# A change to a kernel

A Trainium2 kernel in raw Bass. Each change is traced through the code before it is run; then its result is given, and at the end why.

## The inputs

The reference program's inputs, by name, type and shape:

~~~text
x: float32 [256, 512]
src: int32 [8192]
dst: int32 [8192]
edge_attr_512: float32 [8192, 512]
node_vec1: float32 [256, 1]
L0_gnn_gcn_W: float32 [7, 512, 512]
L0_gnn_gcn_b: float32 [7, 512]
L0_gnn_norm_g: float32 [7, 512]
L0_gnn_norm_b: float32 [7, 512]
L0_gnn_vn_emb: float32 [512]
L0_gnn_vn_W1: float32 [6, 512, 512]
L0_gnn_vn_b1: float32 [6, 512]
L0_gnn_vn_g: float32 [6, 512]
L0_gnn_vn_beta: float32 [6, 512]
L0_gnn_vn_W2: float32 [6, 512, 512]
L0_gnn_vn_b2: float32 [6, 512]
L1_gnn_f_w1: float32 [64, 16]
L1_gnn_f_b1: float32 [16]
L1_gnn_f_w2: float32 [16, 16]
L1_gnn_f_b2: float32 [16]
L1_gnn_s1_w: float32 [4, 16, 512]
L1_gnn_s1_b: float32 [4, 512]
L1_gnn_b1_w: float32 [4, 16, 512]
L1_gnn_b1_b: float32 [4, 512]
L1_gnn_wq: float32 [4, 512, 512]
L1_gnn_bq: float32 [4, 512]
L1_gnn_wk: float32 [4, 512, 512]
L1_gnn_bk: float32 [4, 512]
L1_gnn_wv: float32 [4, 512, 512]
L1_gnn_bv: float32 [4, 512]
L1_gnn_wo: float32 [4, 512, 512]
L1_gnn_bo: float32 [4, 512]
L1_gnn_s2_w: float32 [4, 16, 512]
L1_gnn_s2_b: float32 [4, 512]
L1_gnn_b2_w: float32 [4, 16, 512]
L1_gnn_b2_b: float32 [4, 512]
L1_gnn_m_w1: float32 [4, 512, 512]
L1_gnn_m_b1: float32 [4, 512]
L1_gnn_m_w2: float32 [4, 512, 512]
L1_gnn_m_b2: float32 [4, 512]
L2_gnn_wc: float32 [512, 512]
L2_gnn_wn: float32 [512, 512]
L2_gnn_bias: float32 [512]
L3_gnn_path_coeffs: float32 [64]
L3_gnn_path_indices: int32 [64, 3]
~~~

## The kernel

This version passes the check below. Parts that the changes do not touch are left out, as marked.

~~~python
from contextlib import ExitStack
import concourse.bass as bass
import concourse.mybir as mybir
import numpy as np
F32 = mybir.dt.float32
BF16 = mybir.dt.bfloat16
I32 = mybir.dt.int32
ALU = mybir.AluOpType
ACT = mybir.ActivationFunctionType
AX = mybir.AxisListType
P = 128
N = 256
NT = N // P
D = 512
CT = D // P
E = 8192
ET = E // P
LAYERS = 7
BLOCKS = 4
HEADS = 4
DH = D // HEADS
NF = 32
NC = 16
SEGS, EXT, PATHS = 16, 32, 64
GROUPS = 4
TG = -(-ET // GROUPS)
SIZES = [min(TG, ET - g * TG) for g in range(GROUPS)]
RING = 4
EDGE_AT = [0, 3, 0, 3]
SOURCE_AT = [1, 4, 2, 1]
SUM_AT = [2, 1, 4, 2]
ZERO_CUT = (2, 8)
HOT = 8
BY_ACT = 3
LN_EPS = 1e-5
MSG_EPS = 1e-7
AHEAD = 2
CONSTS = 17
MASKED = -1e30
TINY = 1e-30
DEN_SCALE = float(2.0 ** 40)
DEN_SHIFT = float(40 * np.log(2.0))
DEN_TINY = float(2.0 ** -60)
TWO_PI = 2 * np.pi
PI_A = 6.28125
PI_B = float(np.floor((TWO_PI - PI_A) * 2 ** 24) / 2 ** 24)
PI_C = float(TWO_PI - PI_A - PI_B)
ROUND = 12582912.0
PI_CLIP = 3.1415925
COL_A = [("norm_g", LAYERS), ("norm_b", LAYERS), ("vn_emb", 1), ("vn_g", LAYERS - 1), ("vn_beta", LAYERS - 1)]
COL_B = [("vn_b1", LAYERS - 1), ("vn_b2", LAYERS - 1), ("bq", BLOCKS), ("bk", BLOCKS), ("m_b1", BLOCKS)]
def column_table():
    at, col = {}, 0
    for name, n in COL_A + COL_B:
        at[name] = col
        col += CT * n
    return at, CT * sum(n for _, n in COL_A), CT * sum(n for _, n in COL_B)
# ... lines 58 to 62 left out
    def __init__(self, eng, sem):
        self.eng, self.sem, self.base, self.n = eng, sem, 0, 0
    def link(self, ins):
        self.mark(ins)
        self.await_marked()
    def mark(self, ins):
        self.n += 1
        ins.then_inc(self.sem, 1)
    def await_marked(self):
        self.eng.wait_ge(self.sem, self.base + self.n)
    def enter(self, it, per):
        self.outer, self.start, self.per = self.base, self.base + self.n, per
        self.base, self.n = it * per + self.start, 0
    def leave(self, times):
        assert self.n == self.per, self.n
        self.base, self.n = self.start, self.per * times
def gnn_stack_kernel(nc, A, out):
    COL, NCOL_A, NCOL_B = column_table()
    ctx = ExitStack()
    with ctx:
        def sb(name, shape, dt=F32):
            return ctx.enter_context(nc.sbuf_tensor(name, shape, dt))
        def sem(name):
            return ctx.enter_context(nc.semaphore(name))
        PS = ctx.enter_context(nc.psum_tensor("PS", [P, 8, 512], F32))
        def chunks(bank):
            return PS[:, bank:bank + 2, :].rearrange("p b (c n) -> p (b c) n", n=N)
        GW = TG * D
        big = sb("big", [P, 5 * GW])
        part = [big[:, i * GW:(i + 1) * GW].rearrange("p (j d) -> p j d", j=TG) for i in range(5)]
        assert 6 * CT * D <= 2 * GW and 10 * 1024 <= 2 * GW
        W = big[:, GW:GW + 6 * CT * D]
        wbuf = [W[:, i * CT * D:(i + 1) * CT * D].rearrange("p (c n) -> p c n", c=CT) for i in range(6)]
        R = big[:, 3 * GW:3 * GW + 10 * 1024]
        spare = big[:, 3 * GW + 10 * 1024:5 * GW]
        def region(k, n=1):
            return R[:, 1024 * k:1024 * (k + n)]
        def as_c(ap):
            return ap.rearrange("p (c n) -> p c n", c=CT)
        def as_t(ap):
            return ap.rearrange("p (t n) -> p t n", t=NT)
        x = sb("x", [P, NT, D])
        h = sb("h", [P, NT, D])
        xn = sb("xn", [P, NT, D])
# ... lines 107 to 123 left out
        tail = sb("tail", [P, 8 * D])
        brow = tail[:, 0:4 * D]
        tabw = tail[0:NC + 1, 4 * D:8 * D].rearrange("q (i k d) -> q i k d", i=2, k=2)
        prod = tail[:, 0:RING * TG * EXT].rearrange("p (r j u) -> p r j u", r=RING, u=EXT)
        assert RING * TG * EXT <= 4 * D
        hotd = xn[:, :, :].rearrange("p t (i n) -> p (t i) n", n=N)
        dst_i = region(2)[:, 0:ET].bitcast(I32)
        src_i = sb("src_i", [P, ET], I32)
        src_f, src_n = (region(2)[:, i * ET:(i + 1) * ET] for i in (2, 3))
        dst_f = sb("dst_f", [P, ET])
        dst_n = sb("dst_n", [P, ET])
        iota_f = sb("iota_f", [P, N])
# ... lines 136 to 150 left out
        zero, ln_tiny, den_shift, one, ln_eps = (consts[:, i:i + 1] for i in range(5))
# ... lines 152 to 187 left out
        path = sb("path", [1, (PATHS + AHEAD) * 4], I32)
        path_raw = sb("path_raw", [1, PATHS * 3], I32)
        coef = sb("coef", [P, PATHS])
# ... lines 191 to 194 left out
        x2_in = [sem(f"x2_in{g}") for g in range(GROUPS)]
# ... lines 196 to 198 left out
        zeroed, consts_set, edges_f, hot_ready, src_squared, src_hot, hot_used, cnt_set, cntT_done = map(
            sem, ["zeroed", "consts_set", "edges_f", "hot_ready", "src_squared", "src_hot", "hot_used", "cnt_set",
                  "cntT_done"])
# ... lines 202 to 221 left out
        beta_done, beta_ready, alpha_done, gamma_done = map(sem, ["beta_done", "beta_ready", "alpha_done", "gamma_done"])
        h_ready, hot_squared, hotd_ready, acc_zero, path_step, tile_summed, final = map(
            sem, ["h_ready", "hot_squared", "hotd_ready", "acc_zero", "path_step", "tile_summed", "final"])
        h_rows = nc.dram_tensor("h_rows", (N, D), F32, kind="Internal").ap()
        block = ctx.enter_context(nc.Block())
        def halves(bank):
            return PS[:, bank, :].rearrange("p (t d) -> p t d", t=NT)
        def bias_of(i):
            k = min(i, 3)
            return brow[:, k * D:(k + 1) * D]
        def rows(ap):
            return ap.rearrange("(c p) n -> p c n", p=P)
        def one_row(ap):
            return ap.rearrange("(a n) -> a n", a=1)
        def nodes(ap):
            return ap.rearrange("(t p) d -> p t d", p=P)
        @block.sync
        def _(sp):
            def load_w(i, weight, bias):
                sp.dma_start(wbuf[i], rows(weight)).then_inc(w_in[i], 16)
                if bias is not None:
                    sp.dma_start(bias_of(i), spread(one_row(bias))).then_inc(w_in[i], 16)
            def spread(row):
                return row.to_broadcast([P, D])
            def load_tab(i, b):
                ws, bs, wb, bb = [("s1_w", "s1_b", "b1_w", "b1_b"), ("s2_w", "s2_b", "b2_w", "b2_b")][i]
                sp.dma_start(tabw[0:NC, i, 0, :], A["L1_gnn_" + ws][b, :, :]).then_inc(tabw_in[i], 16)
                sp.dma_start(tabw[0:NC, i, 1, :], A["L1_gnn_" + wb][b, :, :]).then_inc(tabw_in[i], 16)
                sp.dma_start(tabw[NC:NC + 1, i, 0, :], A["L1_gnn_" + bs][bass.ds(b, 1), :]).then_inc(tabw_in[i], 16)
                sp.dma_start(tabw[NC:NC + 1, i, 1, :], A["L1_gnn_" + bb][bass.ds(b, 1), :]).then_inc(tabw_in[i], 16)
# ... lines 252 to 259 left out
            for tile, names in ((par_a, COL_A), (par_b, COL_B)):
                r = 0
                for name, n in names:
                    full = ("L1_gnn_" if name in ("bq", "bk", "m_b1") else "L0_gnn_") + name
                    a = A[full]
                    a = a.rearrange("(c p) -> c p", p=P) if n == 1 else a.rearrange("l (c p) -> (l c) p", p=P)
                    sp.dma_start(tile[r:r + CT * n, :], a).then_inc(par_in, 16)
                    r += CT * n
            sp.dma_start(path_raw[:], A["L3_gnn_path_indices"].rearrange("(a k) c -> a (k c)", a=1)).then_inc(path_in, 16)
            sp.dma_start(coef[:], one_row(A["L3_gnn_path_coeffs"]).to_broadcast([P, PATHS])).then_inc(path_in, 16)
            load_w(0, A["L0_gnn_gcn_W"][0], A["L0_gnn_gcn_b"][0])
            load_w(1, A["L0_gnn_vn_W1"][0], None)
            load_w(2, A["L0_gnn_vn_W2"][0], None)
            for k, name in enumerate(("norm_g", "norm_b")):
                sp.dma_start(gb[:, k, :], A["L0_gnn_" + name][LAYERS - 1:LAYERS, :].to_broadcast([P, D])).then_inc(gb_in, 16)
            load_w(5, A["L1_gnn_wv"][0], A["L1_gnn_bv"][0])
            load_tab(0, 0)
            load_tab(1, 0)
            def edge_group(g):
                rows_of = A["edge_attr_512"].rearrange("(p t) d -> p t d", t=ET)
                sp.dma_start(part[EDGE_AT[g]][:, 0:SIZES[g], :], rows_of[:, g * TG:g * TG + SIZES[g], :]).then_inc(x2_in[g], 16)
            edge_group(0)
            def conv_weights(l):
                sp.wait_ge(conv_done, l * 2)
                sp.wait_ge(bias_added, l)
                sp.dma_start(wbuf[0], rows(A["L0_gnn_gcn_W"][bass.ds(l, 1)].rearrange("a k n -> (a k) n"))).then_inc(w_in[0], 16)
                sp.dma_start(bias_of(0), spread(A["L0_gnn_gcn_b"][bass.ds(l, 1), :])).then_inc(w_in[0], 16)
            with sp.Fori(1, LAYERS - 1) as l:
                conv_weights(l)
                sp.wait_ge(w1_turned, l * CT)
                sp.dma_start(wbuf[1], rows(A["L0_gnn_vn_W1"][bass.ds(l, 1)].rearrange("a k n -> (a k) n"))).then_inc(w_in[1], 16)
                sp.wait_ge(w2_turned, l * CT)
                sp.dma_start(wbuf[2], rows(A["L0_gnn_vn_W2"][bass.ds(l, 1)].rearrange("a k n -> (a k) n"))).then_inc(w_in[2], 16)
            conv_weights(LAYERS - 1)
            sp.wait_ge(w1_turned, (LAYERS - 1) * CT)
# ... lines 295 to 304 left out
            def w_at(name, b):
                return rows(A["L1_gnn_" + name][bass.ds(b, 1)].rearrange("a k n -> (a k) n"))
            with sp.Fori(0, BLOCKS - 1) as b:
# ... lines 308 to 315 left out
                sp.wait_ge(v_ready, b * 2 + 2)
                sp.dma_start(bias_of(5), spread(A["L1_gnn_bv"][bass.ds(b + 1, 1), :])).then_inc(w_in[5], 16)
                sp.wait_ge(tab_done, b * 8 + 8)
                load_tab(1, b + 1)
                sp.wait_ge(proj_done, b * 2 + 2)
                sp.dma_start(wbuf[0], w_at("wo", b + 1)).then_inc(w_in[0], 16)
                sp.wait_ge(bias_added, b * 2 + (LAYERS + 1))
                sp.dma_start(bias_of(0), spread(A["L1_gnn_bo"][bass.ds(b + 1, 1), :])).then_inc(w_in[0], 16)
                sp.wait_ge(up_done, b * 2 + 2)
                sp.dma_start(wbuf[1], w_at("m_w1", b + 1)).then_inc(w_in[1], 16)
                sp.wait_ge(down_done, b * 2 + 2)
                sp.dma_start(wbuf[2], w_at("m_w2", b + 1)).then_inc(w_in[2], 16)
                sp.wait_ge(bias_added, b * 2 + (LAYERS + 2))
                sp.dma_start(bias_of(2), spread(A["L1_gnn_m_b2"][bass.ds(b + 1, 1), :])).then_inc(w_in[2], 16)
            sp.wait_ge(q_done, 2 * BLOCKS)
            load_w(3, A["L2_gnn_wn"], None)
# ... lines 332 to 336 left out
                sp.dma_start(nodes(h_rows)[:, t, :], h[:, t, :]).then_inc(h_kept, 16)
            edge_group(1)
            for g in range(2, GROUPS):
                sp.wait_ge(path_step, (g - 1) * 2 * PATHS)
                edge_group(g)
            sp.wait_ge(final, 1)
            sp.dma_start(nodes(out)[:, 0, :], x[:, 0, :]).then_inc(out_done, 16)
# ... lines 344 to 347 left out
        def _(pool):
            pool.memset(ident[:], 0.0).then_inc(zeroed, 1)
            pool.memset(ones[:], 1.0).then_inc(consts_set, 1)
            pool.memset(consts[:, 0:1], 0.0).then_inc(consts_set, 1)
            pool.memset(consts[:, 1:2], DEN_TINY).then_inc(consts_set, 1)
            pool.memset(consts[:, 2:3], DEN_SHIFT).then_inc(consts_set, 1)
            pool.memset(one, 1.0).then_inc(consts_set, 1)
            pool.memset(ln_eps, LN_EPS).then_inc(consts_set, 1)
            pool.memset(condT[:], 1.0).then_inc(consts_set, 1)
            pool.iota(iota_f[:], pattern=[[1, N]], base=0, channel_multiplier=0,
                      allow_small_or_imprecise_dtypes=True).then_inc(consts_set, 1)
            pool.iota(iota_b[:], pattern=[[1, N]], base=0, channel_multiplier=0,
                      allow_small_or_imprecise_dtypes=True).then_inc(consts_set, 1)
            pool.iota(iota_p[:], pattern=[[P, NT]], base=0, channel_multiplier=1,
                      allow_small_or_imprecise_dtypes=True).then_inc(consts_set, 1)
            for k in range(2):
                half = slice(NF * k, NF * (k + 1))
                pool.wait_ge(consts_set, 10 + 3 * k)
                pool.iota(freq_i[half, :], pattern=[[0, 1]], base=1, channel_multiplier=1).then_inc(consts_set, 1)
                pool.memset(freq[half, 1:2], 0.25 * k).then_inc(consts_set, 1)
                pool.memset(freq[half, 2:3], float(np.pi / 2) * k).then_inc(consts_set, 1)
            pool.wait_ge(zeroed, 1)
            pool.wait_ge(consts_set, CONSTS - 1)
            pool.affine_select(out=ident[:], in_=ident[:], compare_op=ALU.not_equal, fill=1.0, base=0,
                               pattern=[[-1, P]], channel_multiplier=1).then_inc(consts_set, 1)
            steps = Steps(pool, pool_step)
            link = steps.link
            pool.wait_ge(consts_set, CONSTS)
            pool.wait_ge(noise_in, 16 * 5)
            link(pool.tensor_scalar(freq[:, 0:1], freq_i[:], float(np.float32(TWO_PI / 16)), None, ALU.mult))
            link(pool.tensor_scalar(emb, emb, freq[:, 0:1], None, ALU.mult))
            link(pool.tensor_scalar(turns, emb, float(1 / TWO_PI), freq[:, 1:2], ALU.mult, ALU.add))
            link(pool.tensor_scalar(turns, turns, ROUND, None, ALU.add))
            link(pool.tensor_scalar(turns, turns, -ROUND, None, ALU.add))
            for third in (PI_A, PI_B, PI_C):
                link(pool.tensor_scalar(turn_part, turns, third, None, ALU.mult))
                link(pool.tensor_tensor(emb, emb, turn_part, ALU.subtract))
            link(pool.tensor_scalar(turns, emb, freq[:, 2:3], PI_CLIP, ALU.add, ALU.min))
            pool.tensor_scalar(turns, turns, -PI_CLIP, None, ALU.max).then_inc(angle_set, 1)
            def zero_sums(g):
                pool.memset(part[SUM_AT[g]][:, ZERO_CUT[1]:SIZES[g], :], 0.0).then_inc(acc_zero, 1)
            def fetch_sources(g):
                for j in range(SIZES[g]):
                    tile = g * TG + j
                    pool.indirect_dma_start(out=part[SOURCE_AT[g]][:, j, :], out_offset=None, in_=h_rows,
                                            in_offset=bass.IndirectOffsetOnAxis(ap=src_i[:, tile:tile + 1], axis=0)
                                            ).then_inc(x1_in[g], 16)
            pool.wait_ge(alpha_done, 2)
            pool.wait_ge(beta_done, 2)
            zero_sums(0)
            pool.wait_ge(edges_in, 32)
            pool.wait_ge(h_kept, 16 * NT)
            fetch_sources(0)
            fetch_sources(1)
            for g in range(1, GROUPS):
                pool.wait_ge(path_step, g * 2 * PATHS)
                zero_sums(g)
                if g + 1 < GROUPS:
                    pool.wait_ge(tile_summed, g * TG)
                    fetch_sources(g + 1)
        @block.scalar
        def _(act):
            steps = Steps(act, act_step)
            def rsqrt_estimate(n):
                act.wait_ge(ln_var, n + 1)
                steps.link(act.activation(lnv[:], mv[:, :, 1], ACT.Ln, bias=ln_eps))
                act.activation(est[:], lnv[:], ACT.Exp, bias=zero, scale=-0.5).then_inc(ln_est, 1)
            def turned(tr):
                for b in range(2):
                    act.wait_ge(tr_done, tr * 2 + (b + 1))
                    yield b
            def hot_turn(i, first):
                for k in range(HOT - BY_ACT, HOT):
                    if not first:
                        act.wait_ge(hot_used, i * HOT + (k + 1 - HOT))
                    act.activation(hot_s[:, k, :], iota_f[:], ACT.Square,
                                   bias=src_n[:, bass.ds(i * HOT + k, 1)]).then_inc(src_squared, 1)
                for k in range(HOT - BY_ACT, HOT):
                    n = k + 1 - (HOT - BY_ACT)
                    act.wait_ge(src_squared, i * BY_ACT + n)
                    act.activation(hot_s[:, k, :], hot_s[:, k, :], ACT.Relu, bias=one, scale=-1.0).then_inc(src_hot, 1)
            act.preload_act_table_set("natural_log_exp_and_others")
            act.wait_ge(consts_set, CONSTS)
# ... lines 431 to 439 left out
            def turned_weights(l, wT, banks, turned_w, wT_set, outs):
                for o in outs:
                    act.wait_ge(turned_w, l * CT + (o + 1 - CT))
                    act.activation(wT[:, o, :], PS[:, banks[o], :], ACT.Copy).then_inc(wT_set, 1)
# ... lines 444 to 482 left out
            def table(k, part):
                for t in range(NT):
                    act.wait_ge(tab_done, k * 4 + (2 * part + t + 1))
                    act.activation(tab[:, part, t, :], PS[:, 4 + 2 * part + t, :], ACT.Identity,
                                   bias=zero if part else one).then_inc(tab_ready, 1)
            def y_turned(k):
                for b in turned(k + TR_BLOCK):
                    act.activation(hT[:, 2 * b:2 * b + 2, :], chunks(0)[:, 2 * b:2 * b + 2, :], ACT.Copy).then_inc(yT_ready, 1)
            with act.Fori(0, BLOCKS) as b:
# ... lines 492 to 506 left out
                for i in range(2):
                    act.wait_ge(pT_done, b * 4 + (2 * i + 1))
                    act.activation(probT[:, 0, 2 * i:2 * i + 2, :], chunks(4)[:, 2 * i:2 * i + 2, :],
                                   ACT.Copy).then_inc(pT_act, 1)
                for i in range(2):
                    act.wait_ge(o_done, b * 2 + (i + 1))
                    act.activation(oT[:, 2 * i:2 * i + 2, :], chunks(0)[:, 2 * i:2 * i + 2, :], ACT.Copy).then_inc(o_ready, 1)
                table(b * 2 + 1, 0)
                rsqrt_estimate(b * 2 + (LN_BLOCK + 1))
                table(b * 2 + 1, 1)
                y_turned(b * 2 + 1)
                for c in range(CT):
                    act.wait_ge(up_done, b * 2 + (c // 2 + 1))
                    act.activation(mT[:, c, :], chunks(2)[:, c, :], ACT.Relu,
                                   bias=cols[:, bass.ds(b * CT + (COL["m_b1"] + c), 1)]).then_inc(up_ready, 1)
            steps.leave(BLOCKS)
            rsqrt_estimate(LN_L2)
            for b in turned(TR_L2):
                act.activation(hT[:, 2 * b:2 * b + 2, :], chunks(0)[:, 2 * b:2 * b + 2, :], ACT.Relu, bias=zero).then_inc(yT_ready, 1)
            for t in range(NT):
                act.wait_ge(beta_done, t + 1)
                act.activation(v[:, t, :], PS[:, 2 + t, :], ACT.Copy).then_inc(beta_ready, 1)
            rsqrt_estimate(LN_L3)
            def hot(tile, u, count):
                act.activation(hotd[:, u, :], iota_f[:], ACT.Square, bias=dst_n[:, bass.ds(tile, 1)]).then_inc(hot_squared, 1)
                act.wait_ge(hot_squared, count)
                act.activation(hotd[:, u, :], hotd[:, u, :], ACT.Relu, bias=one, scale=-1.0).then_inc(hotd_ready, 1)
            def zero_sums(g):
                cut = part[SUM_AT[g]][:, ZERO_CUT[0]:ZERO_CUT[1], :].rearrange("p j d -> p (j d)")
                act.activation(cut, zero.to_broadcast([P, (ZERO_CUT[1] - ZERO_CUT[0]) * D]), ACT.Copy).then_inc(acc_zero, 1)
            act.wait_ge(h_ready, NT)
            zero_sums(0)
            for u in range(RING):
                hot(u, u, u + 1)
            done = 1
            for g in range(GROUPS):
                if g + 1 < GROUPS:
                    act.wait_ge(path_step, (g + 1) * 2 * PATHS)
                    zero_sums(g + 1)
                upto = ((g + 1) * TG - 1) // RING + 1 if g < GROUPS - 1 else ET // RING
                with act.Fori(done, upto) as q:
                    for u in range(RING):
                        act.wait_ge(tile_summed, q * RING + (u + 1 - RING))
                        hot(q * RING + u, u, q * RING + (u + 1))
                done = upto
        @block.tensor
        def _(pe):
            def mm(o, lhsT, rhs, start, stop):
                return pe.matmul(o, lhsT, rhs, start=start, stop=stop)
            with pe.Fori(0, ET // HOT) as i:
                for k in range(HOT):
                    pe.wait_ge(hot_ready, i * (2 * HOT - BY_ACT) + (k + 1 + min(k + 1, HOT - BY_ACT)))
                    if k >= HOT - BY_ACT:
                        pe.wait_ge(src_hot, i * BY_ACT + (k + 1 - (HOT - BY_ACT)))
# ... lines 561 to 563 left out
                    ins.then_inc(hot_used, 1)
            pe.wait_ge(consts_set, CONSTS)
            pe.wait_ge(par_in, 16 * (len(COL_A) + len(COL_B)))
            pe.transpose(PS[:, 0, 0:NCOL_A], par_a, ident[0:NCOL_A, 0:NCOL_A]).then_inc(par_turned, 1)
            pe.transpose(PS[:, 1, 0:NCOL_B], par_b, ident[0:NCOL_B, 0:NCOL_B]).then_inc(par_turned, 1)
# ... lines 569 to 576 left out
            def turn(tr, ready, value):
                for t in range(NT):
                    pe.wait_ge(ready, value + (t + 1))
                    for c in range(CT):
                        ins = pe.transpose(chunks(0)[:, c, t * P:(t + 1) * P], xn[:, t, c * P:(c + 1) * P], ident[:])
                        if t == NT - 1 and c % 2:
                            ins.then_inc(tr_done, 1)
            def dense(bank, inT, i, done, ready, value):
                for t in range(NT):
                    for c in range(CT):
                        if t == 0 and c % 2 == 0 and ready is not None:
                            pe.wait_ge(ready, value + (c // 2 + 1))
                        ins = mm(PS[:, bank + t, :], inT[:, c, t * P:(t + 1) * P], wbuf[i][:, c, :], c == 0, c == CT - 1)
                    ins.then_inc(done, 1)
            def dense_T(bank, i, inT, done, ready, value):
                for o in range(CT):
                    for c in range(CT):
                        if o == 0 and c % 2 == 0 and ready is not None:
                            pe.wait_ge(ready, value + (c // 2 + 1))
                        ins = mm(chunks(bank)[:, o, :], wbuf[i][:, c, o * P:(o + 1) * P], inT[:, c, :], c == 0, c == CT - 1)
                    if o % 2:
                        ins.then_inc(done, 1)
            def layer0(l, first):
                def turn_weights(i, banks, done):
                    for o in range(CT):
                        for c in range(CT):
                            ins = pe.transpose(PS[:, banks[o], c * P:(c + 1) * P], wbuf[i][:, c, o * P:(o + 1) * P], ident[:])
                        ins.then_inc(done, 1)
                def spread_column(bank, col, done):
                    for c in range(CT):
                        ins = mm(PS[:, bank, c * P:(c + 1) * P], col[:, c:c + 1].to_broadcast([P, P]), ident[:], True, True)
                    ins.then_inc(done, 1)
# ... lines 609 to 655 left out
            def table(k, i, b):
                pe.wait_ge(tabw_in[i], b * 64 + 64)
                for j in range(4):
                    t = j % 2
                    mm(PS[:, 4 + j, :], condT[:, t * P:(t + 1) * P], tabw[:, i, j // 2, :], True, True).then_inc(tab_done, 1)
# ... lines 661 to 714 left out
                for t in range(NT):
                    ins = mm(PS[:, 6 + s, :], cntT[:, t, s * P:(s + 1) * P], v[:, t, :], t == 0, t == NT - 1)
                ins.then_inc(gamma_done, 1)
            def add_tile(g, j, u):
                pe.wait_ge(hotd_ready, j + (g * TG + 1))
                for t in range(NT):
                    ins = pe.matmul(PS[:, t, :], hotd[:, u, t * P:(t + 1) * P],
                                    part[SUM_AT[g]][:, bass.ds(j, 1), :].rearrange("p a d -> p (a d)"),
                                    start=False, stop=True, skip_group_check=True)
                ins.then_inc(tile_summed, 1)
            def sum_group(g):
                pe.wait_ge(path_step, (g + 1) * 2 * PATHS)
                with pe.Fori(0, SIZES[g] // RING) as q:
                    for u in range(RING):
                        add_tile(g, q * RING + u, (g * TG + u) % RING)
                for j in range(SIZES[g] // RING * RING, SIZES[g]):
                    add_tile(g, j, (g * TG + j) % RING)
            for g in range(GROUPS):
                sum_group(g)
        @block.vector
        def _(dve):
            steps = Steps(dve, dve_step)
            link = steps.link
            carried = []
            def carry():
                carried.append(0)
                dve.memset(idle[0:1, len(carried):len(carried) + 1], 0.0)
            def newton(y, a, w, o, n):
                for c in range(n):
                    ins = dve.scalar_tensor_tensor(out=a[:, c:c + 1], in0=y[:, c:c + 1], scalar=w[:, c:c + 1],
                                                   in1=y[:, c:c + 1], op0=ALU.mult, op1=ALU.mult)
                link(ins)
                link(dve.tensor_scalar(a, a, -0.5, 1.5, ALU.mult, ALU.add))
                link(dve.tensor_tensor(o, y, a, ALU.mult))
            def stats(t, inp):
                return dve.bn_stats(st[:, t, :], inp[:, t, :])
            def variance(n):
                carry()
                for t in range(NT):
                    ins = dve.bn_aggr(mv[:, t, :], st[:, t, :])
                ins.then_inc(ln_var, 1)
                dve.wait_ge(ln_var, n + 1)
                steps.mark(dve.tensor_scalar(var[:], mv[:, :, 1], LN_EPS, None, ALU.add))
            def refine(n):
                steps.await_marked()
                dve.wait_ge(ln_est, n + 1)
                newton(est[:], nwt[:], var[:], rstd[:], NT)
            def take_stats(inp):
                for t in range(NT):
                    ins = stats(t, inp)
                link(ins)
            def layer_norm(n, inp):
                variance(n)
                refine(n)
                for t in range(NT):
                    dve.tensor_scalar(xn[:, t, :], inp[:, t, :], mv[:, t, 0:1], rstd[:, t:t + 1],
                                      ALU.subtract, ALU.mult).then_inc(ln_out, 1)
            def residual(bank, done, value):
                for t in range(NT):
                    dve.wait_ge(done, value + (t + 1))
                    link(dve.tensor_tensor(h[:, t, :], PS[:, bank + t, :], h[:, t, :], ALU.add))
                    ins = stats(t, h)
                link(ins)
            def add_bias(i, to):
                for t in range(NT):
                    ins = dve.tensor_tensor(to[:, t, :], to[:, t, :], bias_of(i), ALU.add)
                ins.then_inc(bias_added, 1)
# ... lines 782 to 790 left out
            def hot(tile, k):
                if k < HOT - BY_ACT:
                    dve.tensor_scalar(hot_s[:, k, :], iota_b[:], src_f[:, bass.ds(tile, 1)], None, ALU.is_equal).then_inc(hot_ready, 1)
                dve.tensor_scalar(hot_d[:, k, :], iota_b[:], dst_f[:, bass.ds(tile, 1)], None, ALU.is_equal).then_inc(hot_ready, 1)
            for k in range(HOT):
                hot(k, k)
            with dve.Fori(1, ET // HOT) as i:
                for k in range(HOT):
                    dve.wait_ge(hot_used, i * HOT + (k + 1 - HOT))
                    hot(i * HOT + k, k)
            dve.wait_ge(hot_used, ET)
            for s in range(NT):
                dve.tensor_copy(cnt[:, s, :], PS[:, 2 + s, 0:N]).then_inc(cnt_set, 1)
# ... lines 804 to 813 left out
            dve.wait_ge(cols_set, 4)
            dve.wait_ge(path_in, 32)
            dve.wait_ge(path_clear, 1)
            table = path[0:1, :].rearrange("a (r k) -> a r k", k=4)
            raw = path_raw[0:1, :].rearrange("a (r k) -> a r k", k=3)
            dve.tensor_scalar(table[:, 0:PATHS, 0:2], raw[:, :, 0:2], EXT, None, ALU.mult)
            link(dve.tensor_scalar(table[:, AHEAD:, 2:3], raw[:, :, 2:3], EXT, None, ALU.mult))
            def vn_product(bank, wT):
                for o in range(CT):
                    ins = dve.tensor_tensor_reduce(out=scrap[:, o, :], in0=PS[:, bank, :], in1=wT[:, o, :], scale=1.0,
                                                   scalar=0.0, op0=ALU.mult, op1=ALU.add, accum_out=vhid[:, o:o + 1])
                link(ins)
            dve.wait_ge(cond_a, 1)
            dve.tensor_scalar(cz, PS[0:NC, 6, 0:N], fb[:, 0:1], None, ALU.add).then_inc(cond_z, 1)
            def layer0(l, first):
                layer_norm(l, x if first else h)
                dve.wait_ge(hT_ready, l * CT + CT)
# ... lines 831 to 834 left out
                    def par(name):
                        return cols[:, bass.ds(l * CT + (COL[name] - CT), CT)]
# ... lines 837 to 928 left out
            def cond_norm(k):
                variance(k + LN_BLOCK)
                for t in range(NT):
                    dve.wait_ge(tab_ready, k * 4 + (t + 1))
                    ins = dve.scalar_tensor_tensor(out=xn[:, t, :], in0=h[:, t, :], scalar=mv[:, t, 0:1],
                                                   in1=tab[:, 0, t, :], op0=ALU.subtract, op1=ALU.mult)
                link(ins)
                refine(k + LN_BLOCK)
                for t in range(NT):
                    dve.wait_ge(tab_ready, k * 4 + (t + 3))
                    dve.scalar_tensor_tensor(out=xn[:, t, :], in0=xn[:, t, :], scalar=rstd[:, t:t + 1],
                                             in1=tab[:, 1, t, :], op0=ALU.mult, op1=ALU.add).then_inc(y_ready, 1)
# ... lines 941 to 1011 left out
            dve.wait_ge(ln_out, OUT_L3 * 2 + 2)
            for t in range(NT):
                dve.tensor_scalar(h[:, t, :], xn[:, t, :], 0.0, None, ALU.max).then_inc(h_ready, 1)
            dve.memset(PS[:, 0:NT, :], 0.0)
            regs = [[dve.alloc_register(f"path{u}_{k}") for k in range(4)] for u in range(RING)]
            for g in range(GROUPS):
                dve.wait_ge(x2_in[g], 16)
                dve.wait_ge(x1_in[g], 16 * SIZES[g])
                n = SIZES[g]
                xs, xe, sums = (part[at[g]][:, 0:n, :] for at in (SOURCE_AT, EDGE_AT, SUM_AT))
                def path_rows(row, lo, n_rows, slot, first_sums=False):
                    dve.load([r for four in regs[0:n_rows] for r in four], path[0:1, bass.ds(row * 4, 4 * n_rows)])
                    for j in range(n_rows):
                        i1, i2, i3 = (dve.snap(r, min_val=0, max_val=(SEGS - 1) * EXT) for r in regs[j][0:3])
                        if j == 0 and first_sums:
                            dve.wait_ge(acc_zero, (g + 1) * 3)
                        if lo + j >= AHEAD:
                            dve.wait_ge(path_step, row * 2 + (g * 2 * PATHS + 2 * j + 1 - 2 * AHEAD))
                            o = sums[:, :, bass.ds(i3, EXT)]
                            dve.tensor_tensor(o, o, prod[:, (slot + j - AHEAD) % RING, 0:n, :], ALU.add).then_inc(path_step, 1)
                        if lo + j < PATHS:
                            dve.scalar_tensor_tensor(
                                out=prod[:, (slot + j) % RING, 0:n, :], in0=xs[:, :, bass.ds(i1, EXT)],
                                scalar=coef[:, bass.ds(row + j, 1)], in1=xe[:, :, bass.ds(i2, EXT)],
                                op0=ALU.mult, op1=ALU.mult).then_inc(path_step, 1)
                path_rows(0, 0, AHEAD, 0)
                dve.memset(part[SUM_AT[g]][:, 0:ZERO_CUT[0], :], 0.0).then_inc(acc_zero, 1)
                path_rows(AHEAD, AHEAD, RING, AHEAD, first_sums=True)
                with dve.Fori(0, PATHS // RING // 2 - 1) as q:
                    for half in range(2):
                        path_rows(q * (2 * RING) + (half * RING + RING + AHEAD), AHEAD, RING, AHEAD)
                last = PATHS - RING + AHEAD
                path_rows(last, last, RING, last % RING)
            for t in range(NT):
                dve.wait_ge(tile_summed, ET)
                dve.tensor_tensor(x[:, t, :], PS[:, t, :], x[:, t, :], ALU.add).then_inc(final, 1)
_OUTS = [((N, D), "float32")]
def kernel(**inputs):
# ... lines 1050 to 1055 left out
    for name in inputs:
        a = _np.ascontiguousarray(inputs[name])
        arrays[f"in_{name}_dram"] = a
        args[name] = nc.dram_tensor(f"in_{name}_dram", a.shape, _mybir.dt.from_np(a.dtype), kind="ExternalInput").ap()
    shape, dtype = _OUTS[0]
    out = nc.dram_tensor("out_0_dram", shape, _mybir.dt.from_np(_np.dtype(dtype)), kind="ExternalOutput").ap()
# ... lines 1062 to 1065 left out
~~~

## The check

Each version is built for the chip and then run in the instruction-level simulator with its race detector on. The run must end, and the outputs must be finite and agree with the reference within bounds. A version can fail by a data race, a semaphore race, a deadlock, NaN or inf, wrong values, a read of memory that it has not written, or a refusal by the build. The simulator fills memory that was never written with NaN and refuses most reads of bytes that still belong to an earlier tile.

## Change 1, to the kernel above

~~~diff
--- before.py
+++ after.py
@@ -22,13 +22,22 @@
 NF = 32
 NC = 16
 SEGS, EXT, PATHS = 16, 32, 64
-GROUPS = 4
-TG = -(-ET // GROUPS)
-SIZES = [min(TG, ET - g * TG) for g in range(GROUPS)]
+SIZES = [10, 14, 14, 14, 12]
+GROUPS = len(SIZES)
+TG = max(SIZES)
+START = [sum(SIZES[:g]) for g in range(GROUPS + 1)]
+assert START[GROUPS] == ET
 RING = 4
-EDGE_AT = [0, 3, 0, 3]
-SOURCE_AT = [1, 4, 2, 1]
-SUM_AT = [2, 1, 4, 2]
+SETS = 5
+SUMMED = PATHS - 4 * SETS
+SUMMED_FIRST = 16
+SUMMED_PER_SET = (SUMMED - SUMMED_FIRST) // (SETS - 1)
+assert SUMMED_FIRST + SUMMED_PER_SET * (SETS - 1) == SUMMED
+STEPS = 2 * SUMMED
+EDGE_AT = [0, 3, 0, 3, 0]
+SOURCE_AT = [1, 4, 2, 1, 4]
+SUM_AT = [2, 1, 4, 2, 1]
+SPREAD_AT = 3
 ZERO_CUT = (2, 8)
 HOT = 8
 BY_ACT = 3
@@ -126,7 +135,19 @@
         tabw = tail[0:NC + 1, 4 * D:8 * D].rearrange("q (i k d) -> q i k d", i=2, k=2)
         prod = tail[:, 0:RING * TG * EXT].rearrange("p (r j u) -> p r j u", r=RING, u=EXT)
         assert RING * TG * EXT <= 4 * D
-        hotd = xn[:, :, :].rearrange("p t (i n) -> p (t i) n", n=N)
+        assert RING * TG * EXT + TG * P <= 8 * D
+        prods = [tail[:, RING * TG * EXT:RING * TG * EXT + TG * P].rearrange("p (j q) -> p j q", q=P), sb("prods1", [P, TG, P])]
+        hotd_xn = xn[:, :, :].rearrange("p t (i n) -> p (t i) n", n=N)
+        hotd_more = sb("hotd_more", [P, TG - 4, N])
+        def hotd(j):
+            return hotd_xn[:, j, :] if j < 4 else hotd_more[:, j - 4, :]
+        rows_all = spare[:, N:N + 3 * PATHS].bitcast(I32)
+        lane = sb("lane", [P, 1])
+        negcol = sb("negcol", [P, 2, SETS])
+        setcoef = sb("setcoef", [P, SETS])
+        place = part[SPREAD_AT].rearrange("p j d -> p (j d)")
+        spread_rows = place[:, 0:SETS * D].rearrange("p (s h n) -> p s h n", s=SETS, n=N)
+        set_sums = place[:, SETS * D:SETS * D + SETS * N].rearrange("p (s n) -> p s n", s=SETS)
         dst_i = region(2)[:, 0:ET].bitcast(I32)
         src_i = sb("src_i", [P, ET], I32)
         src_f, src_n = (region(2)[:, i * ET:(i + 1) * ET] for i in (2, 3))
@@ -222,6 +243,8 @@
         beta_done, beta_ready, alpha_done, gamma_done = map(sem, ["beta_done", "beta_ready", "alpha_done", "gamma_done"])
         h_ready, hot_squared, hotd_ready, acc_zero, path_step, tile_summed, final = map(
             sem, ["h_ready", "hot_squared", "hotd_ready", "acc_zero", "path_step", "tile_summed", "final"])
+        segment_in, lanes_set, negcol_set, set_ready, set_used, place_squared, place_ready, sums_out = map(
+            sem, ["segment_in", "lanes_set", "negcol_set", "set_ready", "set_used", "place_squared", "place_ready", "sums_out"])
         h_rows = nc.dram_tensor("h_rows", (N, D), F32, kind="Internal").ap()
         block = ctx.enter_context(nc.Block())
         def halves(bank):
@@ -277,8 +300,10 @@
             load_tab(1, 0)
             def edge_group(g):
                 rows_of = A["edge_attr_512"].rearrange("(p t) d -> p t d", t=ET)
-                sp.dma_start(part[EDGE_AT[g]][:, 0:SIZES[g], :], rows_of[:, g * TG:g * TG + SIZES[g], :]).then_inc(x2_in[g], 16)
+                sp.dma_start(part[EDGE_AT[g]][:, 0:SIZES[g], :], rows_of[:, START[g]:START[g + 1], :]).then_inc(x2_in[g], 16)
             edge_group(0)
+            sp.dma_start(rows_all, A["L3_gnn_path_indices"].rearrange("(a k) c -> a (k c)", a=1).to_broadcast([P, 3 * PATHS])
+                         ).then_inc(segment_in, 16)
             def conv_weights(l):
                 sp.wait_ge(conv_done, l * 2)
                 sp.wait_ge(bias_added, l)
@@ -337,7 +362,7 @@
                 sp.dma_start(nodes(h_rows)[:, t, :], h[:, t, :]).then_inc(h_kept, 16)
             edge_group(1)
             for g in range(2, GROUPS):
-                sp.wait_ge(path_step, (g - 1) * 2 * PATHS)
+                sp.wait_ge(path_step, (g - 1) * STEPS)
                 edge_group(g)
             sp.wait_ge(final, 1)
             sp.dma_start(nodes(out)[:, 0, :], x[:, 0, :]).then_inc(out_done, 16)
@@ -360,8 +385,15 @@
                       allow_small_or_imprecise_dtypes=True).then_inc(consts_set, 1)
             pool.iota(iota_p[:], pattern=[[P, NT]], base=0, channel_multiplier=1,
                       allow_small_or_imprecise_dtypes=True).then_inc(consts_set, 1)
+            for q in range(4):
+                pool.wait_ge(consts_set, 10)
+                if q:
+                    pool.wait_ge(lanes_set, q)
+                pool.iota(lane[EXT * q:EXT * (q + 1), :], pattern=[[0, 1]], base=0, channel_multiplier=-1,
+                          allow_small_or_imprecise_dtypes=True).then_inc(lanes_set, 1)
             for k in range(2):
                 half = slice(NF * k, NF * (k + 1))
+                pool.wait_ge(lanes_set, 4)
                 pool.wait_ge(consts_set, 10 + 3 * k)
                 pool.iota(freq_i[half, :], pattern=[[0, 1]], base=1, channel_multiplier=1).then_inc(consts_set, 1)
                 pool.memset(freq[half, 1:2], 0.25 * k).then_inc(consts_set, 1)
@@ -388,7 +420,7 @@
                 pool.memset(part[SUM_AT[g]][:, ZERO_CUT[1]:SIZES[g], :], 0.0).then_inc(acc_zero, 1)
             def fetch_sources(g):
                 for j in range(SIZES[g]):
-                    tile = g * TG + j
+                    tile = START[g] + j
                     pool.indirect_dma_start(out=part[SOURCE_AT[g]][:, j, :], out_offset=None, in_=h_rows,
                                             in_offset=bass.IndirectOffsetOnAxis(ap=src_i[:, tile:tile + 1], axis=0)
                                             ).then_inc(x1_in[g], 16)
@@ -400,10 +432,10 @@
             fetch_sources(0)
             fetch_sources(1)
             for g in range(1, GROUPS):
-                pool.wait_ge(path_step, g * 2 * PATHS)
+                pool.wait_ge(path_step, g * STEPS)
                 zero_sums(g)
                 if g + 1 < GROUPS:
-                    pool.wait_ge(tile_summed, g * TG)
+                    pool.wait_ge(tile_summed, START[g])
                     fetch_sources(g + 1)
         @block.scalar
         def _(act):
@@ -527,28 +559,42 @@
                 act.wait_ge(beta_done, t + 1)
                 act.activation(v[:, t, :], PS[:, 2 + t, :], ACT.Copy).then_inc(beta_ready, 1)
             rsqrt_estimate(LN_L3)
-            def hot(tile, u, count):
-                act.activation(hotd[:, u, :], iota_f[:], ACT.Square, bias=dst_n[:, bass.ds(tile, 1)]).then_inc(hot_squared, 1)
-                act.wait_ge(hot_squared, count)
-                act.activation(hotd[:, u, :], hotd[:, u, :], ACT.Relu, bias=one, scale=-1.0).then_inc(hotd_ready, 1)
+            def hot(g, j):
+                tile = START[g] + j
+                act.activation(hotd(j), iota_f[:], ACT.Square, bias=dst_n[:, tile:tile + 1]).then_inc(hot_squared, 1)
+                act.wait_ge(hot_squared, tile + 1)
+                act.activation(hotd(j), hotd(j), ACT.Relu, bias=one, scale=-1.0).then_inc(hotd_ready, 1)
             def zero_sums(g):
                 cut = part[SUM_AT[g]][:, ZERO_CUT[0]:ZERO_CUT[1], :].rearrange("p j d -> p (j d)")
                 act.activation(cut, zero.to_broadcast([P, (ZERO_CUT[1] - ZERO_CUT[0]) * D]), ACT.Copy).then_inc(acc_zero, 1)
+            def place_rows():
+                for s in range(SETS):
+                    for half in range(2):
+                        at = spread_rows[:, s, half, :]
+                        act.activation(at, iota_f[:], ACT.Square, bias=negcol[:, half, s:s + 1]).then_inc(place_squared, 1)
+                        act.wait_ge(place_squared, 2 * s + half + 1)
+                        act.activation(at, at, ACT.Relu, bias=one, scale=-1.0).then_inc(place_ready, 1)
             act.wait_ge(h_ready, NT)
             zero_sums(0)
-            for u in range(RING):
-                hot(u, u, u + 1)
-            done = 1
-            for g in range(GROUPS):
-                if g + 1 < GROUPS:
-                    act.wait_ge(path_step, (g + 1) * 2 * PATHS)
-                    zero_sums(g + 1)
-                upto = ((g + 1) * TG - 1) // RING + 1 if g < GROUPS - 1 else ET // RING
-                with act.Fori(done, upto) as q:
-                    for u in range(RING):
-                        act.wait_ge(tile_summed, q * RING + (u + 1 - RING))
-                        hot(q * RING + u, u, q * RING + (u + 1))
-                done = upto
+            for j in range(SIZES[0]):
+                hot(0, j)
+            for g in range(1, GROUPS):
+                for j in range(SIZES[g - 1], SIZES[g]):
+                    if g > 1:
+                        act.wait_ge(tile_summed, START[g - 1])
+                    hot(g, j)
+                act.wait_ge(path_step, g * STEPS)
+                zero_sums(g)
+                if g == GROUPS - 1:
+                    act.wait_ge(negcol_set, 1)
+                    place_rows()
+                for j in range(min(SIZES[g - 1], SIZES[g])):
+                    act.wait_ge(tile_summed, START[g - 1] + j + 1)
+                    hot(g, j)
+            for s in range(SETS):
+                act.wait_ge(set_used, (GROUPS - 1) * SETS + s + 1)
+                act.activation(set_sums[:, s, :], PS[:, 2 + s // 2, (s % 2) * N:(s % 2 + 1) * N], ACT.Copy,
+                               scale=setcoef[:, s:s + 1]).then_inc(sums_out, 1)
         @block.tensor
         def _(pe):
             def mm(o, lhsT, rhs, start, stop):
@@ -715,22 +761,39 @@
                 for t in range(NT):
                     ins = mm(PS[:, 6 + s, :], cntT[:, t, s * P:(s + 1) * P], v[:, t, :], t == 0, t == NT - 1)
                 ins.then_inc(gamma_done, 1)
-            def add_tile(g, j, u):
-                pe.wait_ge(hotd_ready, j + (g * TG + 1))
-                for t in range(NT):
-                    ins = pe.matmul(PS[:, t, :], hotd[:, u, t * P:(t + 1) * P],
-                                    part[SUM_AT[g]][:, bass.ds(j, 1), :].rearrange("p a d -> p (a d)"),
+            def add_tile(g, j):
+                for t in range(NT):
+                    ins = pe.matmul(PS[:, t, :], hotd(j)[:, t * P:(t + 1) * P], part[SUM_AT[g]][:, j, :],
                                     start=False, stop=True, skip_group_check=True)
                 ins.then_inc(tile_summed, 1)
             def sum_group(g):
-                pe.wait_ge(path_step, (g + 1) * 2 * PATHS)
-                with pe.Fori(0, SIZES[g] // RING) as q:
-                    for u in range(RING):
-                        add_tile(g, q * RING + u, (g * TG + u) % RING)
-                for j in range(SIZES[g] // RING * RING, SIZES[g]):
-                    add_tile(g, j, (g * TG + j) % RING)
+                pe.wait_ge(path_step, (g + 1) * STEPS)
+                for j in range(SIZES[g]):
+                    add_tile(g, j)
+            def sum_set(g, s):
+                n = g * SETS + s
+                pe.wait_ge(set_ready, n + 1)
+                for j in range(SIZES[g]):
+                    pe.wait_ge(hotd_ready, START[g] + j + 1)
+                    ins = pe.matmul(PS[:, 2 + s // 2, (s % 2) * N:(s % 2 + 1) * N], prods[n % 2][:, j, :], hotd(j),
+                                    start=False, stop=True, skip_group_check=True)
+                ins.then_inc(set_used, 1)
+            def spread_set(s):
+                pe.wait_ge(place_ready, 2 * SETS)
+                pe.wait_ge(sums_out, s + 1)
+                for t in range(NT):
+                    pe.matmul(PS[:, t, :], set_sums[:, s, t * P:(t + 1) * P],
+                              spread_rows[:, s, :, :].rearrange("p h n -> p (h n)"),
+                              start=False, stop=True, skip_group_check=True)
             for g in range(GROUPS):
-                sum_group(g)
+                if g:
+                    sum_group(g - 1)
+                for s in range(SETS):
+                    sum_set(g, s)
+                    if g == GROUPS - 1 and s:
+                        spread_set(s - 1)
+            spread_set(SETS - 1)
+            sum_group(GROUPS - 1)
         @block.vector
         def _(dve):
             steps = Steps(dve, dve_step)
@@ -814,6 +877,17 @@
             dve.wait_ge(cols_set, 4)
             dve.wait_ge(path_in, 32)
             dve.wait_ge(path_clear, 1)
+            dve.wait_ge(lanes_set, 4)
+            dve.wait_ge(segment_in, 16)
+            segment_of = rows_all.rearrange("p (s q c) -> p s q c", q=4, c=3)[:, SUMMED // 4:, :, 2]
+            coef_of = coef[:, SUMMED:].rearrange("p (s q) -> p s q", q=4)
+            for q in range(4):
+                quarter = slice(EXT * q, EXT * (q + 1))
+                dve.tensor_scalar(negcol[quarter, 0, :], segment_of[quarter, :, q], -float(EXT), lane[quarter, 0:1],
+                                  ALU.mult, ALU.add)
+                ins = dve.tensor_copy(setcoef[quarter, :], coef_of[quarter, :, q])
+            link(ins)
+            dve.tensor_scalar(negcol[:, 1, :], negcol[:, 0, :], float(N), None, ALU.add).then_inc(negcol_set, 1)
             table = path[0:1, :].rearrange("a (r k) -> a r k", k=4)
             raw = path_raw[0:1, :].rearrange("a (r k) -> a r k", k=3)
             dve.tensor_scalar(table[:, 0:PATHS, 0:2], raw[:, :, 0:2], EXT, None, ALU.mult)
@@ -1012,36 +1086,47 @@
             dve.wait_ge(ln_out, OUT_L3 * 2 + 2)
             for t in range(NT):
                 dve.tensor_scalar(h[:, t, :], xn[:, t, :], 0.0, None, ALU.max).then_inc(h_ready, 1)
-            dve.memset(PS[:, 0:NT, :], 0.0)
+            dve.memset(PS[:, 0:NT + (SETS + 1) // 2, :], 0.0)
             regs = [[dve.alloc_register(f"path{u}_{k}") for k in range(4)] for u in range(RING)]
             for g in range(GROUPS):
                 dve.wait_ge(x2_in[g], 16)
                 dve.wait_ge(x1_in[g], 16 * SIZES[g])
                 n = SIZES[g]
                 xs, xe, sums = (part[at[g]][:, 0:n, :] for at in (SOURCE_AT, EDGE_AT, SUM_AT))
-                def path_rows(row, lo, n_rows, slot, first_sums=False):
-                    dve.load([r for four in regs[0:n_rows] for r in four], path[0:1, bass.ds(row * 4, 4 * n_rows)])
-                    for j in range(n_rows):
-                        i1, i2, i3 = (dve.snap(r, min_val=0, max_val=(SEGS - 1) * EXT) for r in regs[j][0:3])
-                        if j == 0 and first_sums:
-                            dve.wait_ge(acc_zero, (g + 1) * 3)
-                        if lo + j >= AHEAD:
-                            dve.wait_ge(path_step, row * 2 + (g * 2 * PATHS + 2 * j + 1 - 2 * AHEAD))
-                            o = sums[:, :, bass.ds(i3, EXT)]
-                            dve.tensor_tensor(o, o, prod[:, (slot + j - AHEAD) % RING, 0:n, :], ALU.add).then_inc(path_step, 1)
-                        if lo + j < PATHS:
-                            dve.scalar_tensor_tensor(
-                                out=prod[:, (slot + j) % RING, 0:n, :], in0=xs[:, :, bass.ds(i1, EXT)],
-                                scalar=coef[:, bass.ds(row + j, 1)], in1=xe[:, :, bass.ds(i2, EXT)],
-                                op0=ALU.mult, op1=ALU.mult).then_inc(path_step, 1)
-                path_rows(0, 0, AHEAD, 0)
+                def load_rows(row, n_rows):
+                    dve.load([r for four in regs[0:n_rows] for r in four], path[0:1, row * 4:(row + n_rows) * 4])
+                    return [[dve.snap(r, min_val=0, max_val=(SEGS - 1) * EXT) for r in four[0:3]] for four in regs[0:n_rows]]
+                def add_product(row, i3):
+                    dve.wait_ge(path_step, g * STEPS + 2 * row + 1)
+                    o = sums[:, :, bass.ds(i3, EXT)]
+                    dve.tensor_tensor(o, o, prod[:, row % RING, 0:n, :], ALU.add).then_inc(path_step, 1)
+                def summed_rows(lo, hi):
+                    for first in range(lo, hi, 4):
+                        rows_at = load_rows(first, min(4, hi - first))
+                        for row, (i1, i2, i3) in enumerate(rows_at, first):
+                            if row >= AHEAD:
+                                add_product(row - AHEAD, i3)
+                            if row < SUMMED:
+                                dve.scalar_tensor_tensor(
+                                    out=prod[:, row % RING, 0:n, :], in0=xs[:, :, bass.ds(i1, EXT)],
+                                    scalar=coef[:, row:row + 1], in1=xe[:, :, bass.ds(i2, EXT)],
+                                    op0=ALU.mult, op1=ALU.mult).then_inc(path_step, 1)
+                def set_rows(s):
+                    if g * SETS + s >= 2:
+                        dve.wait_ge(set_used, g * SETS + s - 1)
+                    for q, (i1, i2, _) in enumerate(load_rows(SUMMED + 4 * s, 4)):
+                        ins = dve.tensor_tensor(prods[(g * SETS + s) % 2][:, 0:n, q * EXT:(q + 1) * EXT],
+                                                xs[:, :, bass.ds(i1, EXT)], xe[:, :, bass.ds(i2, EXT)], ALU.mult)
+                    ins.then_inc(set_ready, 1)
+                set_rows(0)
                 dve.memset(part[SUM_AT[g]][:, 0:ZERO_CUT[0], :], 0.0).then_inc(acc_zero, 1)
-                path_rows(AHEAD, AHEAD, RING, AHEAD, first_sums=True)
-                with dve.Fori(0, PATHS // RING // 2 - 1) as q:
-                    for half in range(2):
-                        path_rows(q * (2 * RING) + (half * RING + RING + AHEAD), AHEAD, RING, AHEAD)
-                last = PATHS - RING + AHEAD
-                path_rows(last, last, RING, last % RING)
+                summed_rows(0, AHEAD)
+                dve.wait_ge(acc_zero, (g + 1) * 3)
+                summed_rows(AHEAD, SUMMED_FIRST)
+                for s in range(1, SETS):
+                    set_rows(s)
+                    summed_rows(SUMMED_FIRST + SUMMED_PER_SET * (s - 1), SUMMED_FIRST + SUMMED_PER_SET * s)
+                summed_rows(SUMMED, SUMMED + AHEAD)
             for t in range(NT):
                 dve.wait_ge(tile_summed, ET)
                 dve.tensor_tensor(x[:, t, :], PS[:, t, :], x[:, t, :], ALU.add).then_inc(final, 1)
~~~

### Trace

1. The diff, in order.
- Constants: five groups, `SIZES = [10, 14, 14, 14, 12]`, TG 14, START = [0, 10, 24, 38, 52, 64], SETS 5, SUMMED 44, STEPS 88; `SPREAD_AT = 3`.
- Buffers: `prods` (tail columns 1792 to 3584, and new `prods1`), `hotd(j)` over xn plus new `hotd_more`, `rows_all` in spare, `lane`, `negcol`, `setcoef`, and `spread_rows`/`set_sums` in part 3.
- Eight new semaphores.
- sync: edge slices by START, the `rows_all` load, waits in STEPS.
- pool: four lane iotas, START and STEPS in the fetches.
- scalar: new `hot(g, j)`, `place_rows`, the group loop unrolled and reordered, final copies of banks 2 to 4.
- tensor: static `add_tile`, `sum_set` into banks 2 to 4, `spread_set` into banks 0 and 1.
- vector: `negcol`/`setcoef`, a five-bank memset, `summed_rows`, `set_rows`.

2. Sizes. 10+14+14+14+12 = 64 = ET, so the assert holds. SUMMED = 64 - 20 = 44 and 16 + 7*4 = 44. GW = 7168, so 2*GW = 14336 covers 12288 and 10240. Per partition, `big` loses 5*2*512*4 = 20480 bytes. `hotd_more` adds 10*256*4 = 10240, `prods1` adds 7168, and the small tiles add 64. The total shrinks.

3. Does spare still hold its contents? It now has 14336 - 10240 = 4096 columns, and `rows_all` takes 256 to 448. Other users of spare are not traced here, so nothing is concluded about them.

4. Are the lane and column operands legal and written first? The iotas start at partitions 0, 32, 64 and 96. The vector queue waits `lanes_set` 4 and `segment_in` 16 before reading `lane` and `rows_all`; `coef` is covered by `path_in` 32. `segment_of` is [P, 5, 4] after the slice from 44 // 4 = 11. The second `negcol` half follows `link(ins)`. These inputs have writers.

5. Does `prods[0]` destroy live tail data? It covers the end of brow and tabw columns 2048 to 3584. The last tabw reads are the `table` matmuls; scalar waits `tab_done` and vector waits `tab_ready` in `cond_norm`, before its own later writes. The tabw overlap is ordered.

6. Path steps in group 0: product 0 is step 1, product 1 step 2, add 0 step 3, product 2 step 4, add 1 step 5. Product r for r >= 2 is step 2r, and add r is step 2r+3. `add_product` waits 2r+1, the step of add r-1, and at r = 1 that is 3, past product 1. At the end, add 42 is step 87 and add 43 waits 87. The total is 88 = STEPS. The i3 entry at row r belongs to path r-2, which `table[:, AHEAD:, 2:3]` wrote.

7. Set products: n = 0 and 1 go to different buffers without a wait; n = 2 waits `set_used` 1, when set 0 is consumed. In group 0, `sum_set(0, s)` waits `hotd_ready` up to 10, and its banks were zeroed by the vector memset of banks 0 to 4, which precedes `set_ready`. The bank use begins in order.

8. Part reuse: group 2 loads edges into part 0 after `path_step` 88, when group 0 has read it; group 4 does so after 264. `place` in part 3 is written after 352, past group 3. Set reads raise no path step, but each set precedes later counted adds on the vector queue, which the Trainium skill describes as strict FIFO. No overlap appears.

9. The scalar queue, `hot`. The lines are `then_inc(hot_squared, 1)`, then `act.wait_ge(hot_squared, tile + 1)` with `tile = START[g] + j`. The wait is right only if tiles are issued in ascending order with none skipped. Group 0: j = 0 gives tile 0, count 1, wait 1; j = 9 gives tile 9, count 10, wait 10. All ten pass, and `hotd_ready` ends at 10.

10. Is group 1 ascending too? Its first loop is `for j in range(SIZES[g - 1], SIZES[g])`, which is range(10, 14). With j = 10, tile = START[1] + 10 = 20. The Square on `hotd(10)` has no earlier wait, since `if g > 1` is false, and raises `hot_squared` from 10 to 11. The next line waits for 21. Tiles 10 to 19 would supply the missing ten increments, but they come from `for j in range(min(SIZES[g - 1], SIZES[g]))`, later on this same queue.

11. Can anything else raise `hot_squared`? The only printed increment is inside scalar's `hot`. The passing version used the absolute values u+1 starting from 1, and its tiles alone reach 64, which matches no hidden increments being needed. Scalar therefore waits for itself at 11 of 21.

12. What the others do then. Tensor finishes `sum_set(0, 0..4)` and, after `path_step` 88, `sum_group(0)`. Then `sum_set(1, 0)` waits `hotd_ready` START[1] + 0 + 1 = 11, but the count stays 10. Vector in group 1 writes sets, then waits `acc_zero` 6, of which scalar's `zero_sums(1)` share is missing. Pool's `zero_sums(1)` and vector's memset give at most 5. Sync waits `final`. No queue can release scalar.

13. Group 0's `acc_zero` for comparison: pool, scalar and vector give 3, and the wait asks for 3. Group 0 thus runs to its end, so the stop is at the first tile of group 1. The later scalar code, `place_rows` and the set sums, is never reached.

14. Register pressure: `load_rows` snaps up to 12 values before use, where the earlier code snapped three at a time. The Trainium skill does not say how many registers an engine has, so this stays a small chance of a build refusal.

15. Weighing. The `hot_squared` wait is unsatisfiable on every schedule, in straight-line code with fixed counts. A race among left-out users of spare or a register limit is only possible. The expectation is a hang: scalar at `hot(1, 10)`, with tensor and vector behind it.

Verdict before the run: it deadlocks (chance of passing: 3 in 100).

### Result

The version deadlocked.

~~~text
DeadlockException: Deadlock detected!
simulate(): machine quiescent with 53 timeline(s) still parked — deadlock:
  core 0 I-1861: parked on SemWait { wait: SyncWait { sync_type: semaphore, id: 209, ant_name: Some("hotd_ready"), wait_mode: sem_ge_imm, wait_value: Some(11), wait_reg: None }, receive_overhead_ns: 29 }
  core 0 I-211: parked on SemWait { wait: SyncWait { sync_type: semaphore, id: 211, ant_name: Some("path_step"), wait_mode: sem_ge_imm, wait_value: Some(176), wait_reg: None }, receive_overhead_ns: 0 }
  core 0 I-408: parked on SemWait { wait: SyncWait { sync_type: semaphore, id: 211, ant_name: Some("path_step"), wait_mode: sem_ge_imm, wait_value: Some(176), wait_reg: None }, receive_overhead_ns: 35 }
[cut]
~~~

## Trying a fix

Step 10 found this: scalar issues tile 20 before tiles 10 to 19. The first message line, `hotd_ready` 11, is tensor's `sum_set(1, 0)`; the `path_step` 176 waits lie downstream, and scalar's own entry is cut. Ascending issue repairs both the `hot_squared` and `hotd_ready` counts.

~~~diff
--- before.py
+++ after.py
@@ -580,8 +580,4 @@
                 hot(0, j)
             for g in range(1, GROUPS):
-                for j in range(SIZES[g - 1], SIZES[g]):
-                    if g > 1:
-                        act.wait_ge(tile_summed, START[g - 1])
-                    hot(g, j)
                 act.wait_ge(path_step, g * STEPS)
                 zero_sums(g)
@@ -589,6 +585,6 @@
                     act.wait_ge(negcol_set, 1)
                     place_rows()
-                for j in range(min(SIZES[g - 1], SIZES[g])):
-                    act.wait_ge(tile_summed, START[g - 1] + j + 1)
+                for j in range(SIZES[g]):
+                    act.wait_ge(tile_summed, min(START[g - 1] + j + 1, START[g]))
                     hot(g, j)
             for s in range(SETS):
~~~

Every tile now raises `hot_squared` in tile order, so each wait for `tile + 1` can be met and `hotd_ready` again names the tile finished. Slots 10 to 13 wait only for tile 9's sum, which needs nothing from group 1, so no cycle appears. Faults hidden so far remain possible: left-out users of the moved regions, and the final copies reading one half of a PSUM bank while tensor fills the other. The counts otherwise close, so a pass is likelier. Chance of passing: 77 in 100.

The patched version failed with a data race.

~~~text
PsumBankConflict: PSUM bank conflict (core 0): Activation READ(PS) and the earlier PE WRITE(PS) both use PSUM bank 2, partitions 0-31, and nothing orders them: the earlier instruction is PE instruction #1650 and engine Activation is only synchronized with PE instructions through #1640. Two engines may not access one 2048-byte PSUM bank within the same 32-partition quadrant at the same time, reads included and whether or not their bytes overlap (here partitions 0-127 on PE and 0-127 on Activation): the bank is one single-ported RAM per partition and the hardware does not arbitrate. On trn2 the NEFF runs to completion and NRT reports TRAINIUM_NC_ERROR_TYPE_PSUM_COLLISION (NRT_EXEC_COMPLETED_WITH_ERR, code 1004), a colliding read can return corrupted data and a colliding Activation or DVE write is mostly dropped; measured for every pairing of a PE write, an Activation read or write and a DVE read or write in one block, clean across quadrants and across banks. Order the two with a semaphore wait, or put them on different banks. (neuron-cc's scheduler fences such pairs, in a pass concours
~~~

### A second try, on top of the first

The first fault is gone: the reordered tiles let the run get past the old stop, and a second fault that it hid now shows. The message names an Activation read of bank 2 against PE write #1650, with Activation synchronized only through #1640. Scalar's final copy of set 0 waits `set_used` 21 and reads bank 2 + 0 // 2 = 2. Tensor goes straight from `sum_set(4, 0)` to `sum_set(4, 1)`, whose output is the other half of bank 2. Sets 2 and 3 repeat this in bank 3. The change's per-set wait `+ s + 1` set it off. A copy must wait until its bank's last set is summed: 22, 22, 24, 24, 25. Separate banks would reach banks whose users are partly left out. `spread_set(s - 1)` follows `sum_set(s)`, so the longer waits close no cycle.

~~~diff
--- before.py
+++ after.py
@@ -589,5 +589,5 @@
                     hot(g, j)
             for s in range(SETS):
-                act.wait_ge(set_used, (GROUPS - 1) * SETS + s + 1)
+                act.wait_ge(set_used, (GROUPS - 1) * SETS + min(2 * (s // 2) + 2, SETS))
                 act.activation(set_sums[:, s, :], PS[:, 2 + s // 2, (s % 2) * N:(s % 2 + 1) * N], ACT.Copy,
                                scale=setcoef[:, s:s + 1]).then_inc(sums_out, 1)
~~~

Before scalar reads bank 2 or 3, both halves are now finished; after that tensor writes only later banks and the output banks 0 and 1. `spread_set(0)` waits `sums_out` 1, which needs `set_used` 22, already raised by `sum_set(4, 1)`; `spread_set(2)` likewise follows 24. The new risk is a cycle, and none is found. Wrong values or another late fault in the spreading step stay possible, but its indices and scales agree when recounted. Chance of passing: 87 in 100.

The patched version passed the check.

The run confirms both patches together, in simulation; the patched version was not run on a chip. They cure both faults. "A copy must wait" is too strong: tensor could instead wait for `sums_out` before a bank's second set. Given up are the early fill of slots 10 to 13 ahead of `path_step` 88, and set 2's copy beside `spread_set(1)`. Whether banks 5 and 6 are free rests partly on left-out lines.

## Why change 1 failed

The first rule comes from the code: a wait on a count that only its own queue raises needs those increments issued before it. Before the change, `hot` took its count as an argument, and tiles ran in ascending order. A chip would hang too, as the Trainium skill lists an unsatisfiable semaphore wait among causes of kernel hangs.

The second fault has a rule that the message states: two engines may not access one bank in the same quadrant at once, even at disjoint columns, and the chip does not arbitrate. A semaphore has to order them by bank. The count reached by a bank's first set covers only half of a bank that two sets share. Before the change, scalar copied nothing out of PSUM in this phase; only vector's last reads of banks 0 and 1 did, and they wait for `tile_summed` at ET.

The trace in hindsight. Step 10 decided it, with step 11 excluding another printed source. Step 12 is false in "Sync waits `final`": sync first waits `path_step` 176 for `edge_group(3)`, likely one of the printed waits. Its "writes sets" is also too much: before the wait for `acc_zero` 6, vector writes one set, its share of the zeros and two products. Step 6's "add r is step 2r+3" gives 89 for add 43; the true step is 88. Step 15 overlooked a hazard in printed lines, the bank shared by two sets, which the first try's run then showed. Step 3 left the other users of spare open; the patched version keeps `rows_all` in the same place and passes. Step 14's build refusal did not come, since the build got through.

To carry over. When a change reorders the calls of a helper that waits for an absolute count derived from its index, list the indices in issue order and compare the count at each wait with the value it asks for. Where two results share a PSUM bank, check that a semaphore orders another engine's read of one against the writes of the other: the read waits for those writes, or they wait for the read.
